# A change to a kernel

A Trainium2 kernel in raw Bass. Each change is traced through the code before it is run; then its result is given, and at the end why.

## The inputs

The reference program's inputs, by name, type and shape:

~~~text
x: float32 [8, 256, 128]
ctx_768: float32 [8, 256, 96]
L0_xattn_W_Q: float32 [128, 128]
L0_xattn_W_K: float32 [96, 128]
L0_xattn_W_V: float32 [96, 128]
L0_xattn_W_O: float32 [128, 128]
L0_xattn_ln_lat_g: float32 [128]
L0_xattn_ln_lat_b: float32 [128]
L0_xattn_ln_in_g: float32 [96]
L0_xattn_ln_in_b: float32 [96]
L0_ffn_W_r: float32 [128, 128]
L0_ffn_W_k: float32 [128, 128]
L0_ffn_W_v: float32 [128, 128]
L0_ffn_mu_r: float32 [128]
L0_ffn_mu_k: float32 [128]
L1_xattn_Wq: float32 [128, 128]
L1_xattn_bq: float32 [128]
L1_xattn_Wk: float32 [96, 128]
L1_xattn_bk: float32 [128]
L1_xattn_Wv: float32 [96, 128]
L1_xattn_bv: float32 [128]
L1_xattn_W1: float32 [128, 256]
L1_xattn_b1: float32 [256]
L1_xattn_W2: float32 [256, 128]
L1_xattn_b2: float32 [128]
L1_ffn_router_w: float32 [8, 128]
L1_ffn_w_gate: float32 [8, 256, 128]
L1_ffn_w_up: float32 [8, 256, 128]
L1_ffn_w_down: float32 [8, 128, 256]
L2_xattn_Wq: float32 [128, 128]
L2_xattn_bq: float32 [128]
L2_xattn_Wk: float32 [96, 128]
L2_xattn_bk: float32 [128]
L2_xattn_Wv: float32 [96, 128]
L2_xattn_bv: float32 [128]
L2_xattn_Wo: float32 [128, 128]
L2_xattn_bo: float32 [128]
L2_ffn_ln_g: float32 [128]
L2_ffn_ln_b: float32 [128]
L2_ffn_rW: float32 [128, 8]
L2_ffn_rb: float32 [8]
L2_ffn_W1: float32 [8, 128, 256]
L2_ffn_b1: float32 [8, 256]
L2_ffn_W2: float32 [8, 256, 128]
L2_ffn_b2: float32 [8, 128]
L3_xattn_ln1_g: float32 [128]
L3_xattn_ln1_b: float32 [128]
L3_xattn_ln2_g: float32 [96]
L3_xattn_ln2_b: float32 [96]
L3_xattn_Wq: float32 [128, 128]
L3_xattn_bq: float32 [128]
L3_xattn_Wk: float32 [96, 128]
L3_xattn_bk: float32 [128]
L3_xattn_Wv: float32 [96, 128]
L3_xattn_bv: float32 [128]
L3_xattn_Wo: float32 [128, 128]
L3_xattn_bo: float32 [128]
L3_ffn_gate_w: float32 [8, 128]
L3_ffn_w1: float32 [8, 128, 128]
L3_ffn_w2: float32 [8, 128, 128]
L3_ffn_w3: float32 [8, 128, 128]
L3_ffn_w1s: float32 [1, 128, 128]
L3_ffn_w2s: float32 [1, 128, 128]
L3_ffn_w3s: float32 [1, 128, 128]
~~~

## The kernel

This version passes the check below. Parts that the changes do not touch are left out, as marked.

~~~python
from contextlib import ExitStack
import math
import concourse.bass as bass
from concourse import mybir
import numpy as np
F32 = mybir.dt.float32
BF16 = mybir.dt.bfloat16
I32 = mybir.dt.int32
ALU = mybir.AluOpType
ACT = mybir.ActivationFunctionType
AX = mybir.AxisListType.X
P = 128
B = 8
T = 256
D = 128
C = 96
NT = B * T // P
EPS = 1e-5
NBLK = 4
BLK = B * T // NBLK
BT = BLK // P
# ... lines 22 to 30 left out
PACKS = {
    "consts": [("ident", 128), ("index", 8), ("upper", 128), ("iota", 128), ("earlier", 64), ("fulls", 8)],
# ... lines 33 to 39 left out
    "att3": [("wq", 128), ("wk", 128), ("wv", 128), ("bq", 1), ("bk", 1), ("bv", 128), ("wo", 128), ("bo", 128),
# ... lines 41 to 49 left out
SORTED = ("moe1", "moe3")
EXPERT = {"moe1": 768, "moe3": 384}
PART = {"moe1": (range(0, 8), range(8, NT)), "moe3": (range(0, 6), range(6, 12), range(12, NT))}
NORMED = {"moe1": (range(0, 8), range(8, 14), range(14, NT)), "moe3": PART["moe3"]}
# ... lines 54 to 57 left out
TILES = {s: tuple(part_tiles(tiles) for tiles in PART[s]) for s in SORTED}
PART_AT = {s: tuple(sum(TILES[s][:g]) for g in range(len(PART[s]))) for s in SORTED}
ALL_TILES = {s: sum(TILES[s]) for s in SORTED}
MOST_TILES = max(ALL_TILES.values())
MOST_TOKENS = max(len(tiles) for s in SORTED for tiles in PART[s])
# ... lines 63 to 65 left out
SORT_STEPS = {"stats": ((-1, 3), (2, 3)), "rstd": ((-1, 4), (2, 4)), "norm": ((-1, 8), (2, 6)), "logits": (-1, 15),
              "top": (0, 1), "exp": (0, 2), "first": (0, 4), "second": (0, 6), "mark": (0, 8), "rank": (0, 9),
              "place": (0, 11), "weigh": (1, 12), "load": (2, 6)}
TURN_STEPS = ((-1, 10), (-1, 12), (2, 13), (2, 15))
TURNED_STEPS = ((-1, 11), (-1, 13), (3, 0), (3, 1))
SEND_FROM = 14
ZERO_STEPS = range(-14, -2)
# ... lines 73 to 84 stand in the diff
IN_FLIGHT = 3
REGISTERS = 3
SEND_TILE = 5
FETCH_TILE = 25
ROW_BEATS = {8: [1, 2, 3, 4, 4, 5, 5, 6], 16: [1 + u for u in range(16)]}
# ... lines 90 to 99 left out
MIX_BEATS = {"stats": (5, 5), "rstd": (6, 6), "norm": (7, 10), "turn": (3, 5), "turned": (4, 6), "rk": (6, 10), "gate": (7, 11),
             "gated": (5, 6), "mixed": (6, 7)}
CHAIN = ("turn", "finish", "turn_o", "ot", "proj", "hid", "proj2", "residual")
CHAIN_BEATS = {8: (1, 2, 4, 5, 6, None, None, 7), 16: (1, 2, 4, 5, 6, 7, 9, 10)}
H = HEADS
PER_BATCH = {s: (1, 8) for s in ATT}
PER_MIX = {"ffn0": (1, 8)}
ALL_ATT = {s: (1, 8) for s in (*ATT, "att3")}
AT_ONCE = ("moe1", "moe2", "att3", "moe3")
GROUPS = {s: PART[s] if s in SORTED else (range(0, NT - BT), range(NT - BT, NT)) for s in ("moe1", "moe2", "att3", "moe3")}
# ... lines 110 to 112 left out
PER_PART = {s: (len(PART[s]), 1) for s in SORTED}
CHUNKED = {s: (len(CHUNKS[s]), 1) for s in SORTED}
EVENTS = {
# ... lines 116 to 120 left out
    "zt_psum": {**PER_BATCH, **{s: (4, 1) for s in AT_ONCE}, **CHUNKED, "att3": (8, 1)},
    "zt_ready": {**PER_BATCH, **{s: (4, 1) for s in AT_ONCE}, **CHUNKED, "att3": (8, 1)},
    "x_plus": {"moe2": (2, 1)},
    "x_updated": {**ALL_ATT, "moe2": (8, 4), "moe3": (1, 4)},
    "joined": {s: (NT, 1) for s in SORTED},
# ... lines 126 to 133 left out
    "xb_ready": {s: (1, 8) for s in ("att1", "att2", "att3")},
# ... lines 135 to 164 left out
    "s_psum": {"att3": (1, 8)},
    "smax_ready": {"att3": (1, 8)},
    "nbias_ready": {"att3": (1, 8)},
    "p_ready": {"att3": (1, 8)},
    "rden_ready": {"att3": (1, 8)},
    "pt_psum": {"att3": (1, 8)},
    "pt_ready": {"att3": (1, 8)},
    "pv_psum": {"att3": (1, 8)},
    "logits_psum": {s: (len(GROUPS[s]), 1) for s in MOE},
    "route_steps": {s: (n, 1) for s, n in ROUTE_STEPS.items()},
    "route_exp_in": {s: (len(GROUPS[s]), 1) for s in MOE},
    "route_exp": {s: (len(GROUPS[s]), 1) for s in MOE},
# ... lines 177 to 221 left out
def build(nc, args, out):
    counts = Counts()
    done = counts.done
    with ExitStack() as ctx:
# ... lines 226 to 299 left out
        shared_gate, shared_h = (stack[2][:, :, :, :].rearrange("p h a t -> p (h a t)").bitcast(F32)
# ... lines 301 to 312 left out
        place = sb("place", [P, 2, MOST_TOKENS])
# ... lines 314 to 336 left out
        gathered = [nc.dram_tensor(f"gathered_{g}", (TILES["moe1"][g] * P, D), F32, kind="Internal").ap() for g in range(2)]
        averaged = {(s, g): nc.dram_tensor(f"outputs_{s}_{g}", (TILES[s][g] * P, D), F32, kind="Internal").ap()
                    for s in SORTED for g in range(len(PART[s]))}
# ... lines 340 to 348 left out
        def max_chain(link):
            return lambda s: [row_beats(s)[-1] + MAX_CHAIN[H[s]]["split turn copy".split().index(link)]]
        def head_number(s, a, u):
            return B * sum(H[t] for t in ATT[:ATT.index(s)]) + a * H[s] + u
# ... lines 353 to 358 left out
        def buf(s, b):
            return (B * ATT.index(s) + b) % 3
# ... lines 361 to 375 left out
        def due(flow, step, u, role, beats):
            tail, total = step[0], B * len(FLOWS[flow])
            lag, at = "pmad".index(role), 0
# ... lines 379 to 391 left out
        def chain(link):
            def beats(s):
                k = CHAIN_BEATS[H[s]][CHAIN.index(link)]
# ... lines 395 to 421 left out
        def turn_event(s, i):
            return 4 if s == "att3" and i == 3 else i
        def context_event(i):
            return 4 + i if i else 3
# ... lines 426 to 432 stand in the diff
            n = B * ATT.index(s) + b - back
            return (ATT[n // B], n % B) if n >= 0 else None
        def valid(b):
            return 0 <= b < B
        def wait(eng, name, stage, b, k=None):
            value = done(name, stage, b, k)
            if isinstance(value, int) and value <= 0:
                return
            eng.wait_ge(sem[name], value)
        def before(stage):
            names = [s for s in STAGES if s != "ffn0"]
            return names[names.index(stage) - 1] if names.index(stage) else None
        def after(stage):
            return STAGES[STAGES.index(stage) + 1]
        def wait_x(eng, stage):
            prev = before(stage)
            if prev:
                eng.wait_ge(sem["x_updated"], done("x_updated", prev, 99))
        def uses(s, b):
            return [st for st in ATT for i in range(B)
                    if buf(st, i) == buf(s, b) and (ATT.index(st), i) <= (ATT.index(s), b)]
# ... lines 454 to 459 left out
        def part_of(s, j):
            return [g for g in range(len(PART[s])) if j >= PART_AT[s][g]][-1]
        def table_of(s, g):
            return gathered[g % 2]
        def serial(s, j):
            return sum(ALL_TILES[t] for t in SORTED[:SORTED.index(s)]) + j
        def ring(s, j, n):
            return serial(s, j) % n, 16 * (serial(s, j) // n + 1)
        def loads_of(s):
            heads, j = [], 0
            while j < ALL_TILES[s]:
                alone = j + 1 in (*PART_AT[s], ALL_TILES[s]) or serial(s, j) % AHEAD == AHEAD - 1
# ... lines 472 to 474 left out
        def arrival(s, j):
            head = [h for h, _ in loads_of(s) if h <= j][-1]
            i = serial(s, head) % AHEAD
            same = [h for t in SORTED[:SORTED.index(s) + 1] for h, _ in loads_of(t)
                    if serial(t, h) % AHEAD == i and serial(t, h) <= serial(s, head)]
            return i, 16 * len(same)
        def sending(s, t, k):
            n = (SORTED.index(s) * NT + t) * 2 + k
            return n % IN_FLIGHT, 16 * (n // IN_FLIGHT + 1)
        def sends_of(s, t, i):
            return 16 * len(range(i, (SORTED.index(s) * NT + t) * 2, IN_FLIGHT))
        def fetched(s, t, k):
            n = (SORTED.index(s) * NT + t) * 2 + k
            return n % BACK, 16 * (n // BACK + 1)
        def wait_outputs(eng, s, g):
            for j in range(PART_AT[s][g] + TILES[s][g] - KEPT, PART_AT[s][g] + TILES[s][g]):
# ... lines 491 to 498 left out
        def _(sp):
# ... lines 500 to 510 left out
            for s in ("moe1", "att2", "att3"):
                sp.dma_start(pack[s][:, 0:cols[s]], args[s]).then_inc(loaded[s], 16)
            def load_tile(s, j):
                g, (i, landed) = part_of(s, j), ring(s, j, AHEAD)
                if j == PART_AT[s][g]:
# ... lines 516 to 520 left out
                if j + n > AHEAD:
                    wait(sp, "taken_psum", s, 0, j + n - 1 - AHEAD)
                at = (j - PART_AT[s][g]) * P
                sp.dma_start(taken[:, i:i + n, :], table_of(s, g)[at:at + n * P, :].rearrange("(n p) d -> p n d", p=P))\
                    .then_inc(taken_in[i], 16)
            def clear_rows(n):
                s = "moe1"
                count = ALL_TILES[s] // len(ZERO_STEPS) + 1
                for g in range(len(PART[s])):
# ... lines 530 to 580 left out
            sp.wait_ge(sem["x_updated"], done("x_updated", "moe2", 99))
            sp.dma_start(pack["moe3"][:, 0:cols["moe3"]], args["moe3"]).then_inc(loaded["moe3"], 16)
            pass_tiles("moe3")
            for blk in range(NBLK):
                wait(sp, "x_updated", "moe3", blk)
                wait(sp, "joined", "moe3", 0, (blk + 1) * BT - 1)
                sp.dma_start(out.rearrange("(n p) d -> p n d", p=P)[:, blk * BT:(blk + 1) * BT, :],
                             x_sb[:, blk * BT:(blk + 1) * BT, :]).then_inc(stored, 16)
            sp.wait_ge(stored, 16 * NBLK)
        @block.vector
        def _(dve):
# ... lines 592 to 599 left out
            def take_stats(s, n, context):
# ... lines 601 to 603 left out
                if s == "att2":
                    wait(dve, "joined", before(s), 0, 2 * n + 1)
# ... lines 606 to 631 left out
            def stats_all(s, g, tiles):
                if tiles[-1] == NT - 1:
                    wait_x(dve, s)
                elif before(s) in MOE:
                    wait(dve, "x_updated", before(s), tiles[-1] // BT, E - 1)
                else:
                    wait(dve, "x_updated", before(s), tiles[-1] // 2)
# ... lines 639 to 648 left out
            def apply_all(s, g, tiles):
                wait(dve, "moments_ready", s, 0, g)
                wait(dve, "rstd_ready", s, 0, g)
                wait(dve, "zt_psum", before(s), 99)
                for t in tiles:
                    last = dve.tensor_scalar(z[:, t, :], x_sb[:, t, :], moments[:, t, 0:1], rstd[:, 0, t:t + 1],
                                             ALU.subtract, ALU.mult)
                    if t in [chunk[-1] for chunk in chunks_of(s)]:
                        last.then_inc(sem["z_ready"], 1)
            def plus_norm(s, g):
                tiles = GROUPS[s][g]
                wait(dve, "zt_psum", s, 0, tiles[-1] // BT)
# ... lines 661 to 676 left out
            def residual(s, d):
# ... lines 678 to 682 left out
                dve.tensor_tensor(x_sb[:, 2 * d:2 * d + 2, :],
                                  ps[:, ND, 2 * D:4 * D].rearrange("p (t c) -> p t c", t=2), base, ALU.add)\
                    .then_inc(sem["x_updated"], 1)
# ... lines 686 to 788 left out
            def mix_take_stats(f):
                s = "ffn0"
                wait(dve, "x_updated", "att0", f)
# ... lines 792 to 817 left out
            def batch_stats(b, last_of=None):
                wait(dve, "x_updated", "att3", b)
# ... lines 820 to 824 left out
            def single_head():
# ... lines 826 to 829 left out
                for step in range(B + 2):
# ... lines 831 to 865 left out
                    if valid(d):
                        wait(dve, "proj_psum", s, d)
                        wait(dve, "xb_ready", s, d)
                        dve.tensor_tensor(x_sb[:, 2 * d:2 * d + 2, :], ps[:, 6, 0:2 * D].rearrange("p (t c) -> p t c", t=2),
                                          xb[:, :, :], ALU.add).then_inc(sem["x_updated"], 1)
# ... lines 871 to 895 left out
            def route_logits(s, g):
                chain, over, idx, lgg, rtg, rsg, wg = router_of(s, g)
                lp = logits_at(s, GROUPS[s][g]).rearrange("p (n e) -> p n e", e=E)
                wait(dve, "logits_psum", s, 0, g)
                if s == "moe2":
                    rb = par(s, "rb").unsqueeze(1).to_broadcast([P, len(GROUPS[s][g]), E])
                    chain(dve.tensor_tensor(lgg, lp, rb, ALU.add))
                else:
                    chain(dve.tensor_copy(lgg, lp))
                chain(dve.tensor_reduce(rsg[0], lgg, AX, ALU.max))
                dve.tensor_tensor(rtg[0], lgg, over(rsg[0]), ALU.subtract).then_inc(sem["route_exp_in"], 1)
            def route_pick(s, g, rounds=(0, 1), piece=None):
                chain, over, idx, e_all, rtg, rsg, wg = router_of(s, g)
                for r in rounds:
                    src = e_all if r == 0 else rtg[0]
                    if piece != 1:
                        if r == 0:
                            wait(dve, "route_exp", s, 0, g)
                            chain(dve.tensor_reduce(rsg[0], e_all, AX, ALU.add))
                            chain(dve.reciprocal(rsg[3], rsg[0]))
                        chain(dve.tensor_reduce(rsg[1], src, AX, ALU.max))
                        chain(dve.tensor_tensor(rtg[1], src, over(rsg[1]), ALU.is_equal))
                    if piece != 0:
                        chain(dve.tensor_tensor(rtg[1], rtg[1], idx, ALU.mult))
                        chain(dve.tensor_reduce(rsg[2], rtg[1], AX, ALU.min))
                        chain(dve.tensor_tensor(rtg[2 - r], over(rsg[2]), idx, ALU.is_equal))
                        if r == 0:
                            chain(dve.scalar_tensor_tensor(out=rtg[0], in0=rtg[2], scalar=-2.0, in1=e_all,
                                                           op0=ALU.mult, op1=ALU.add))
            def route_weights(s, g):
                chain, over, idx, e_all, rtg, rsg, wg = router_of(s, g)
                chain(dve.tensor_tensor(rtg[2], rtg[2], rtg[1], ALU.add))
                chain(dve.tensor_tensor(rtg[2], rtg[2], e_all, ALU.mult))
                if s == "moe3":
                    dve.tensor_tensor(wg, rtg[2], over(rsg[3]), ALU.mult).then_inc(sem["weights_ready"], 1)
                else:
                    chain(dve.tensor_tensor(rtg[2], rtg[2], over(rsg[3]), ALU.mult))
                    chain(dve.tensor_reduce(rsg[0], rtg[2], AX, ALU.add))
                    if s == "moe2":
                        chain(dve.tensor_scalar(rsg[0], rsg[0], 1e-8, None, ALU.max))
                    chain(dve.reciprocal(rsg[1], rsg[0]))
                    dve.tensor_tensor(wg, rtg[2], over(rsg[1]), ALU.mult).then_inc(sem["weights_ready"], 1)
                assert s in SORTED or steps_taken[s] == (g + 1) * ROUTE_STEPS[s] // 2
                assert s in SORTED or steps_taken["moe1"] == ROUTE_STEPS["moe1"], steps_taken
                wait(dve, "weights_ready", s, 0, g)
            def mark_picks(s, g):
                chain, over, idx, e_all, rtg, rsg, wg = router_of(s, g)
                if g:
                    wait(dve, "ranks_psum", s, 0, g - 1)
                n = len(GROUPS[s][g])
                dve.tensor_copy(picks[:, 0, 0:n, :], rtg[2])
                dve.tensor_tensor(picks16[:, 0:n, :], rtg[2], rtg[1], ALU.add).then_inc(sem["picked"], 1)
                chain(dve.tensor_copy(picks[:, 1, 0:n, :], rtg[1]))
            def place_tokens(s, g, part):
                chain, over, idx, e_all, rtg, rsg, wg = router_of(s, g)
                tiles, at = GROUPS[s][g], lists_of(s)
                n, ts = len(tiles), slice(tiles[0], tiles[-1] + 1)
# ... lines 953 to 956 left out
                ends = flat(at, 2048 + 320, TILES[s][g], E)
                ended = flat(at, 2048 + 560, TILES[s][g])
                if part == 0:
# ... lines 960 to 968 left out
                if part == 1:
# ... lines 970 to 972 left out
                    chain(dve.tensor_reduce(place[:, :, 0:n], each, AX, ALU.add))
                    dve.tensor_copy(placed[:, :, ts], place[:, :, 0:n]).then_inc(sem["placed_ready"], 1)
                if part == 2:
                    chain(dve.tensor_tensor(each, picked, wg.unsqueeze(1).to_broadcast([P, 2, n, E]), ALU.mult))
                    chain(dve.tensor_reduce(share[:, :, ts], each, AX, ALU.add))
                if part == 3:
                    chain(dve.tensor_tensor(full[:, 2, :], full[:, 0, :], full[:, 1, :], ALU.add))
                    chain(dve.tensor_tensor(ends, full[:, 2, :].unsqueeze(1).to_broadcast([P, TILES[s][g], E]),
                                            par("consts", "iota")[:, 0:TILES[s][g]].unsqueeze(2).to_broadcast([P, TILES[s][g], E]),
                                            ALU.is_le))
                    chain(dve.tensor_reduce(ended, ends, AX, ALU.add))
                    dve.tensor_scalar(expert_at[:, PART_AT[s][g]:PART_AT[s][g] + TILES[s][g]], ended, float(E - 1), float(EXPERT[s]),
                                      ALU.min, ALU.mult).then_inc(sem["experts_ready"], 1)
            def scale_rows(s, g):
                tiles = GROUPS[s][g]
                ts = slice(tiles[0], tiles[-1] + 1)
                for k in range(2):
                    last = dve.tensor_tensor(rows_of[:, k, ts, :], z[:, ts, :],
                                             share[:, k, ts].unsqueeze(2).to_broadcast([P, len(tiles), D]), ALU.mult)
                last.then_inc(sem["rows_scaled"], 1)
            def join_outputs(s, t):
                for k in range(2):
# ... lines 995 to 1001 stand in the diff
                        last = dve.scalar_tensor_tensor(out=x_sb[:, t, :], in0=back[:, n, :], scalar=share[:, k, t:t + 1],
                                                        in1=x_sb[:, t, :], op0=ALU.mult, op1=ALU.add)
                    if k == 0:
                        router_of(s, 0)[0](last)
                last.then_inc(sem["joined"], 1)
            def beside_tile(s, j):
                at = SORT_BEATS
                if j == at["top"]:
                    route_logits(s, 1)
                if j in at["first"]:
                    route_pick(s, 1, (0,), at["first"].index(j))
                if j == at["second"][0]:
                    route_pick(s, 1, (1,))
                if j == at["mark"]:
                    mark_picks(s, 1)
                if j == at["weigh"]:
                    route_weights(s, 1)
                if j in at["place"]:
                    place_tokens(s, 1, at["place"].index(j))
                if j == at["place"][2]:
                    place_tokens(s, 1, 3)
                if j in JOIN_TILES:
                    join_outputs(s, JOIN_TILES.index(j))
# ... lines 1025 to 1069 stand in the diff
                assert steps_taken[s] == ROUTE_STEPS[s], steps_taken
            def multiply_shared(s, blk):
                wait(dve, "shared_gate", s, blk)
                dve.tensor_tensor(shared_h[:, blk, :], ps[:, shared_banks(blk)[1], :], shared_gate[:, blk, :], ALU.mult)\
# ... lines 1074 to 1079 stand in the diff
            def beside_last_tiles(e):
                first = EARLY[0]
                if e == 0:
                    dve.wait_ge(loaded[first], 16)
                    take_stats(first, 0, False)
# ... lines 1085 to 1088 left out
            def sorted_tiles(s):
                tiles, w = ALL_TILES[s], EXPERT[s] // 3
                for j in range(-2, tiles + 1):
                    if 0 <= j + 1 < tiles:
                        i = (j + 1) % 2
                        dve.wait_ge(sem["gate_done"], done("gate_done", s, 0, j + 1))
                        dve.wait_ge(sem["ht_psum"], done("ht_psum", s, 0, j - 1)) if j >= 1 else None
                        dve.tensor_tensor(hidden[:, i, 0:w], ps[:, i, w:2 * w], gate_of[:, i, 0:w], ALU.mult)\
                            .then_inc(sem["h_ready"], 1)
                    if 0 <= j - 1:
                        i, landed = ring(s, j - 1, KEPT)
                        dve.wait_ge(sem["y_psum"], done("y_psum", s, 0, j - 1))
                        if landed > 16:
                            dve.wait_ge(y_out[i], landed - 16)
                        dve.tensor_copy(y_kept[:, i, :], ps[:, 4, 0:D]).then_inc(sem["y_ready"], 1)
                    beside_tile(s, j) if s == "moe1" else beside_late_tile(s, j)
            def add_bias_of_block(i):
                s = "moe2"
                wait(dve, "bias_psum", s, 0, i)
                wait(dve, "x_updated", s, 0, i + 2)
                xs = x_sb[:, i * BT:(i + 1) * BT, :]
                dve.tensor_tensor(xs, xs, ps[:, 6, :].rearrange("p (t c) -> p t c", t=BT), ALU.add)\
                    .then_inc(sem["bias_added"], 1)
                wait(dve, "bias_added", s, 0, i)
            def beside_first_block(s, e):
                if e == 1:
                    plus_norm(s, 1)
                    route_logits(s, 1)
                if e == 3:
                    route_pick(s, 1)
                if e == 4:
                    route_weights(s, 1)
                if s == "moe2" and e >= 4:
                    add_bias_of_block(e - 4)
            def add_y(s, blk, e):
                wait(dve, "y_psum", s, blk, e)
                wait(dve, "x_updated", s, blk, e - 1)
                for t in range(BT):
                    xt = x_sb[:, bass.ds(blk * BT + t, 1), :].rearrange("p a d -> p (a d)")
                    w = weights[:, bass.ds(blk * BT + t, 1), e:e + 1].rearrange("p a d -> p (a d)")
                    last = dve.scalar_tensor_tensor(out=xt, in0=ps[:, 4 + e % 2, t * D:(t + 1) * D],
                                                    scalar=w, in1=xt, op0=ALU.mult, op1=ALU.add)
                last.then_inc(sem["x_updated"], 1)
            def block_of(s, blk, first=False, final=False):
                for e in range(E):
                    if first and e == 0:
                        route_logits(s, 0)
                        route_pick(s, 0)
                        route_weights(s, 0)
# ... lines 1138 to 1143 left out
                    if final and s == "moe2" and e == 1:
                        stats_all("att3", 0, GROUPS["att3"][0])
                    if final and s == "moe2" and e == 3:
                        apply_all("att3", 0, GROUPS["att3"][0])
            def experts(s):
                dve.wait_ge(loaded[s], 16)
                if s == "moe1":
                    stats_all(s, len(NORMED[s]) - 1, NORMED[s][-1])
                    apply_all(s, len(NORMED[s]) - 1, NORMED[s][-1])
                    sorted_tiles(s)
# ... lines 1154 to 1158 left out
                apply_all(s, 1, GROUPS[s][1])
                plus_norm(s, 0)
                block_of(s, 0, True)
                with dve.Fori(1, NBLK - 1) as blk:
                    block_of(s, blk)
                block_of(s, NBLK - 1, final=True)
                add_y(s, NBLK - 1, E - 1)
            for s in STAGES:
# ... lines 1167 to 1170 left out
                elif s == "att3":
# ... lines 1172 to 1175 left out
        def _(pool):
            pool.wait_ge(const_ready, 1)
            def make_rstd_all(s, g, tiles):
                wait(pool, "moments_ready", s, 0, g)
                wait(pool, "z_ready", before(s), 99)
                wait(pool, "x_plus", "moe2", 99) if s == "att3" else None
# ... lines 1182 to 1205 left out
            def add_bias(s, d):
                wait(pool, "mixed", "ffn0", 99) if s == "att1" and d == B - 1 else None
                wait(pool, "x_updated", s, d - 1)
                wait(pool, "joined", "moe1", 0, 2 * d + 1) if s == "att2" else None
# ... lines 1210 to 1296 left out
            def send_row(s, g, t, k):
# ... lines 1298 to 1301 left out
                    wait(pool, "placed_ready", s, 0, g)
                if landed > 16:
                    pool.wait_ge(sent[i], landed - 16)
                if s == "moe3":
# ... lines 1306 to 1312 stand in the diff
                    done_heads = SEND_FROM + 2 * n - COL_BEAT[16]
                    wait(pool, "cols_psum", "att" + s[3:], B - 2 + done_heads // 16, done_heads % 16)
                at = bass.IndirectOffsetOnAxis(ap=placed[:, k, t:t + 1], axis=0)
                row = rows_of[:, k, t, :] if s == "moe3" else z[:, t, :]
                pool.indirect_dma_start(table_of(s, g), at, row, None).then_inc(sent[i], 16)
            def fetch_output(s, t, k):
                g = [t in tiles for tiles in GROUPS[s]].index(True)
# ... lines 1320 to 1322 left out
                if landed > 16:
                    at = 2 * (t - BACK // 2) + k
                    wait(pool, "joined", s, 0, at // 2)
# ... lines 1326 to 1329 left out
                if s == "moe3" and LATE_FETCHES[g] is not None:
                    at = LATE_FETCHES[g] + 2 * (t - GROUPS[s][g][0]) + k
                    wait(pool, "taken_psum", s, 0, min(at, ALL_TILES[s] - 1))
                if s == "moe1" and t < 2 * FETCHED_EARLY:
                    wait(pool, "taken_psum", s, 0, min(FETCH_TILE + 2 * t + k, ALL_TILES[s] - 1))
                at = bass.IndirectOffsetOnAxis(ap=placed[:, k, t:t + 1], axis=0)
                pool.indirect_dma_start(back[:, n, :], None, averaged[s, g], at).then_inc(back_in[n], 16)
            def sorted_tiles(s):
                make_rstd_all(s, len(NORMED[s]) - 1, NORMED[s][-1])
                for t in GROUPS[s][1]:
                    for k in range(2):
                        send_row(s, 1, t, k)
                for t in range(2 * FETCHED_EARLY):
                    for k in range(2):
                        fetch_output(s, t, k)
                    if t == 5:
                        make_rstd(EARLY[0], 0, False)
            def late_parts(s):
# ... lines 1348 to 1350 left out
                make_rstd_all(s, 2, PART[s][2])
# ... lines 1352 to 1358 left out
            for s in STAGES:
# ... lines 1360 to 1364 left out
                if s == "moe1":
                    sorted_tiles(s)
# ... lines 1367 to 1370 left out
                else:
                    make_rstd_all(s, 0, GROUPS[s][0])
                    make_rstd_all(s, 1, GROUPS[s][1])
                    for d in range(B):
                        if d == B // 2:
                            make_rstd_all("moe3", 0, PART["moe3"][0])
                        if d == B - 1:
                            make_rstd_all("moe3", 1, PART["moe3"][1])
                        add_bias(s, d)
        @block.scalar
        def _(act):
            act.wait_ge(const_ready, 1)
            def copy_turned(s, p):
# ... lines 1384 to 1386 left out
                if s == "att0":
                    wait(act, "v_psum", s, p - 1)
                    nc.scalar.activation(dst, ps[:, TURN, 0:T], ACT.Identity, bias=par(s, "xb"), scale=par(s, "xg"))
                    last = nc.scalar.activation(ct[:, 0, :], ps[0:C, TURN, T:2 * T], ACT.Identity, bias=par(s, "cb", C),
                                                scale=par(s, "cg", C))
# ... lines 1392 to 1394 left out
            def copy_all(s, chunks=range(4)):
                if chunks[0] == 0:
                    act.wait_ge(loaded[s], 16)
                for i in chunks:
                    wait(act, "zt_psum", s, 0, turn_event(s, i))
                    if s in MOE:
                        wait(act, "qk_psum", before(s), chunks_of(s)[i][-1] // 2 if s == "moe3" else 99)
                    chunk = chunks_of(s)[i]
                    dst = zt[:, chunk[0] // 2:chunk[-1] // 2 + 1, 1:1 + T]
                    src = ps[:, turn_bank(s, i), 0:len(chunk) * P].rearrange("p (b t) -> p b t", t=T)
                    if s in ("moe2", "att3"):
                        last = nc.scalar.activation(dst, src, ACT.Identity, bias=par(s, "xb"), scale=par(s, "xg"))
                    else:
                        last = nc.scalar.activation(dst, src, ACT.Copy)
                    last.then_inc(sem["zt_ready"], 1)
# ... lines 1410 to 1413 left out
            def fill_ones(i):
                ones = stack[i][MAXROW:MAXROW + 3, :, 1, :].bitcast(F32)
                half = neghalf[MAXROW:MAXROW + 3, 0, 0:1].unsqueeze(2).to_broadcast([3, 16, T // 2])
                nc.scalar.activation(ones, half, ACT.Copy, scale=-2.0 * TWO_ONES).then_inc(maxrow_ones, 1)
            def beat(flow, step, u):
# ... lines 1419 to 1435 left out
                if u == mix_at("turned", heads) and f2 is not None:
                    wait(act, "val_psum", "ffn0", f2)
                    wait(act, "gated", "ffn0", f2 - 1)
                    nc.scalar.activation(val, ps[:, TURN, T:2 * T], ACT.Copy, scale=0.5).then_inc(sem["val_ready"], 1)
# ... lines 1440 to 1446 left out
                for st, b, h in due(flow, step, u, "a", column_beats):
                    i = slot(st, b, h)
                    scale = float(D // H[st]) ** -0.5
# ... lines 1450 to 1502 left out
            def copy_max(s, m):
                wait(act, "maxt_psum", s, m)
                if (s, m) != ("att0", 0):
                    prev_s, prev_b = (s, m - 1) if m else (ATT[ATT.index(s) - 1], B - 1)
# ... lines 1507 to 1510 left out
            def route_exp(s, g):
                ts = slice(GROUPS[s][g][0], GROUPS[s][g][-1] + 1)
                wait(act, "route_exp_in", s, 0, g)
                nc.scalar.activation(lg[:, ts, :], rt[0][:, ts, :], ACT.Exp).then_inc(sem["route_exp"], 1)
# ... lines 1515 to 1518 left out
            def beside_first_block(s, e):
                if e == 0:
                    route_exp(s, 0)
                    copy_all(s, range(3, 4))
                if e == 2:
                    route_exp(s, 1)
                if 3 <= e < 3 + NBLK:
                    copy_weights(s, e - 3)
            def single_head():
                s = "att3"
                scale = float(D) ** -0.5
                for step in range(B + 2):
                    p, m, d = step, step - 1, step - 2
                    if valid(p):
                        if p % 2 == 0:
                            wait(act, "zt_psum", s, 0, context_event(p // 2))
                            wait(act, "v_psum", s, p - 1)
                            nc.scalar.activation(ct[:, :, :], ps[0:C, 7, :].rearrange("p (b t) -> p b t", b=2),
                                                 ACT.Identity, bias=par(s, "cb", C), scale=par(s, "cg", C))\
# ... lines 1538 to 1547 left out
                    if valid(m):
                        wait(act, "smax_ready", s, m)
                        nc.scalar.activation(nbias[:, :], negmax[:, :, 0:1].rearrange("p t h -> p (t h)"), ACT.Copy,
                                             scale=scale).then_inc(sem["nbias_ready"], 1)
                        wait(act, "nbias_ready", s, m)
                        wait(act, "pt_psum", s, m - 1)
                        for t in range(2):
                            last = nc.scalar.activation(prob[:, t, :], ps[:, 2, t * T:(t + 1) * T], ACT.Exp,
                                                        bias=nbias[:, t:t + 1], scale=scale,
                                                        accum_out=den3[:, m % 2, t:t + 1])
                        last.then_inc(sem["p_ready"], 1)
                    if step == 6:
                        copy_all("moe3", range(2))
                    if step == 9:
                        copy_all("moe3", range(2, 4))
# ... lines 1563 to 1566 left out
                    if step == 0:
                        copy_all(s, range(3, 4))
                    if step == 6:
                        route_exp("moe3", 0)
# ... lines 1571 to 1579 left out
            def sorted_tiles(s):
                tiles, w = ALL_TILES[s], EXPERT[s] // 3
                for j in range(-2, tiles):
                    if 0 <= j + 2 < tiles:
                        act.wait_ge(sem["taken_psum"], done("taken_psum", s, 0, j + 2))
                        act.wait_ge(sem["up_psum"], done("up_psum", s, 0, j)) if j >= 0 else None
                        nc.scalar.activation(taken_t[:, j % 2, :], ps[:, 2, 0:P], ACT.Copy).then_inc(sem["taken_ready"], 1)
                    if 0 <= j + 1 < tiles:
                        i = (j + 1) % 2
                        act.wait_ge(sem["up_psum"], done("up_psum", s, 0, j + 1))
                        act.wait_ge(sem["h_ready"], done("h_ready", s, 0, j - 1)) if j >= 1 else None
                        nc.scalar.activation(gate_of[:, i, 0:w], ps[:, i, 0:w], ACT.Silu).then_inc(sem["gate_done"], 1)
                    if 0 <= j:
                        act.wait_ge(sem["ht_psum"], done("ht_psum", s, 0, j))
# ... lines 1594 to 1601 stand in the diff
                    if j == SORT_BEATS["exp"]:
                        route_exp(s, 1)
                    if j in EARLY_TILES:
                        beside_last_tiles(EARLY_TILES.index(j))
            def late_parts(s):
                for blk in range(SHARED_EARLY):
# ... lines 1608 to 1614 stand in the diff
                    .then_inc(sem["shared_gate"], 1)
            def block_of(s, blk, first=False, final=False):
                for e in range(E):
                    for c in range(2):
                        k = 2 * e + c
# ... lines 1620 to 1625 left out
                    if final and s == "moe2" and 5 <= e < 8:
                        copy_all("att3", range(e - 5, e - 4))
            def experts(s):
                block_of(s, 0, True)
                with act.Fori(1, NBLK - 1) as blk:
                    block_of(s, blk)
                block_of(s, NBLK - 1, final=True)
            for s in STAGES:
# ... lines 1634 to 1638 left out
                if s == "att3":
                    single_head()
                elif s == "moe1":
                    sorted_tiles(s)
# ... lines 1643 to 1647 left out
        def _(pe):
            pe.wait_ge(const_ready, 1)
            def turn(s, p):
# ... lines 1651 to 1657 left out
            def turn_all(s, chunks=range(4)):
                for i in chunks:
                    wait(pe, "z_ready", s, 0, i)
                    if i == 2 and s not in SORTED:
                        wait(pe, "zt_ready", s, 0, 0)
                    if s == "moe1" and i == 1:
                        wait(pe, "zt_ready", s, 0, 0)
                    if s == "moe3" and i in (1, 3):
                        wait(pe, "zt_ready", s, 0, i - 1)
                    for k, t in enumerate(chunks_of(s)[i]):
                        last = pe.transpose(ps[:, turn_bank(s, i), k * P:(k + 1) * P], z[:, t, :], ident)
                    last.then_inc(sem["zt_psum"], 1)
            def logits(s, g):
                pe.wait_ge(loaded[s], 16)
                wait(pe, "zt_ready", s, 0, last_chunk(s, g))
                for t in GROUPS[s][g]:
                    last = pe.matmul(logits_at(s, [t]), zt[:, t // 2, 1 + (t % 2) * P:1 + (t % 2 + 1) * P],
                                     par(s, "router"), start=True, stop=True)
                last.then_inc(sem["logits_psum"], 1)
            def turn_weights(s, i):
                wait(pe, "weights_ready", s, 0, 0 if i < NBLK - 1 else 1)
                if i and wt_bank(s, i) == wt_bank(s, i - 1):
                    wait(pe, "wt_ready", s, 0, i - 1)
                for t in range(BT):
                    last = pe.transpose(ps[0:E, wt_bank(s, i), t * P:(t + 1) * P], weights[:, i * BT + t, :], ident)
                last.then_inc(sem["wt_psum"], 1)
            def biases(s, i):
                wait(pe, "wt_ready", s, 0, i)
                wait(pe, "bias_added", s, 0, i - 1) if i else wait(pe, "zt_ready", s, 0)
                for t in range(BT):
                    last = pe.matmul(ps[:, 6, t * D:(t + 1) * D], wt[:, (i * BT + t) * P:(i * BT + t + 1) * P],
                                     par(s, "b2", E), start=True, stop=True)
                last.then_inc(sem["bias_psum"], 1)
            def beside_first_block(s, e):
                if e == 0:
                    logits(s, 0)
                    turn_all(s, range(3, 4))
                if e == 1:
                    logits(s, 1)
                if 3 <= e < 3 + NBLK:
# ... lines 1698 to 1757 left out
            def turn_averages(s, d):
                wait(pe, "nd_ready", s, d)
                wait(pe, "x_updated", s, d - 1) if d or before(s) not in SORTED else None
# ... lines 1761 to 1887 left out
            def single_head():
# ... lines 1889 to 1895 left out
                for step in range(B + 2):
# ... lines 1897 to 1940 left out
                    if step == 8:
                        rank_tokens("moe3", 0)
                    if valid(d):
                        wait(pe, "ot_ready", s, d - 1)
                        turn_o(s, d, 5)
                        wait(pe, "x_updated", s, d - 1)
                        project_o(s, d, 6)
                    if step == 0:
                        turn_all(s, range(3, 4))
                    if step == 6:
                        logits("moe3", 0)
                    if step == 9:
                        wait(pe, "placed_ready", "moe3", 0, 0)
                        logits("moe3", 1)
            def down(s, blk, e):
# ... lines 1956 to 1960 left out
                wait(pe, "x_updated", s, blk, e - 2)
                for t in range(BT):
# ... lines 1963 to 1968 left out
            def beside_last_tiles(e):
                first = EARLY[0]
                if e == 2:
                    pe.wait_ge(loaded[first], 16)
                    turn(first, 0)
                for u in EARLY_BEATS[e]:
                    beat(first, next(steps_of(first)), u)
                if e == E - 1:
                    wait(pe, "qk_ready", first, 0)
                    turn(first, 1)
            def rank_tokens(s, g):
                n = len(GROUPS[s][g])
                wait(pe, "picked", s, 0, g)
                ranks = ranks_at(s, g)
                pe.matmul(ranks[:, 0:n, :], upper16[:, :], picks16[:, 0:n, :], start=True, stop=False, skip_group_check=True)
                for back_by in range(1, n + 1):
                    last = pe.matmul(ranks[:, back_by:n + 1, :], ones16[:, :], picks16[:, 0:n + 1 - back_by, :], start=False,
                                     stop=(back_by == n), skip_group_check=True)
                last.then_inc(sem["ranks_psum"], 1)
            weights_at = {}
            def load_experts(s, tiles):
                g = part_of(s, tiles.start)
                if tiles.start == PART_AT[s][g]:
                    pe.wait_ge(sem["experts_ready"], done("experts_ready", s, 0, g))
                found = nc.values_load_multi_w_load_instructions(
                    expert_at[0:1, tiles], [mybir.EngineType.PE], min_val=0, max_val=(E - 1) * EXPERT[s],
                    skip_runtime_bounds_check_because="the program takes the smaller of it and the last expert")[1]
                weights_at.update(zip(range(tiles.start, tiles.stop), found))
            def sorted_tiles(s):
                tiles, w = ALL_TILES[s], EXPERT[s] // 3
                for j in range(-2, tiles + 2):
                    if 0 <= j + 2 < tiles:
# ... lines 2001 to 2004 left out
                        pe.transpose(ps[:, 2, 0:P], taken[:, i, :], ident).then_inc(sem["taken_psum"], 1)
                    if 0 <= j + 1 < tiles:
# ... lines 2007 to 2011 left out
                        if j + 1 + REGISTERS < tiles:
                            load_experts(s, slice(j + 1 + REGISTERS, j + 2 + REGISTERS))
# ... lines 2014 to 2019 left out
                    if 0 <= j - 1 < tiles:
                        pe.wait_ge(sem["ht_ready"], done("ht_ready", s, 0, j - 1))
                        pe.wait_ge(sem["y_ready"], done("y_ready", s, 0, j - 2)) if j >= 2 else None
                        at = weights_at[j - 1]
                        for c in range(w // P):
                            last = pe.matmul(ps[:, 4, 0:D], turned[:, (j - 1) % 2, c * P:(c + 1) * P],
                                             par(s, "experts")[:, bass.ds(at + (2 * w + c * D), D)], start=(c == 0),
# ... lines 2027 to 2035 stand in the diff
                    if j == SORT_BEATS["logits"]:
                        logits(s, 1)
                    if j == SORT_BEATS["rank"]:
                        rank_tokens(s, 1)
# ... lines 2040 to 2061 stand in the diff
                rhs = zt[:, 2 * blk:2 * blk + 2, 1:1 + T]
                pe.matmul(ps[:, shared_banks(blk)[0], :], w1, rhs, start=True, stop=True)
                pe.matmul(ps[:, shared_banks(blk)[1], :], w3, rhs, start=True, stop=True).then_inc(sem["shared_psum"], 1)
            def close_shared(s, blk):
                wait(pe, "shared_h", s, blk)
                for t in range(BT):
                    last = pe.matmul(ps[:, shared_banks(blk)[2], t * D:(t + 1) * D], shared_h[:, blk, t * P:(t + 1) * P],
                                     par(s, "shared")[:, 2 * P:3 * P], start=True, stop=True)
                last.then_inc(sem["shared_y"], 1)
            def block_of(s, blk, first=False, final=False):
                for e in range(E):
# ... lines 2073 to 2085 left out
                    if final and s == "moe2" and 4 <= e < 7:
                        turn_all("att3", range(e - 4, e - 3))
            def experts(s):
                block_of(s, 0, True)
                with pe.Fori(1, NBLK - 1) as blk:
                    block_of(s, blk)
                block_of(s, NBLK - 1, final=True)
                down(s, NBLK - 1, E - 1)
            for s in STAGES:
# ... lines 2095 to 2103 left out
                elif s == "att3":
                    single_head()
                elif s == "moe1":
                    sorted_tiles(s)
# ... lines 2108 to 2111 left out
def columns(inputs):
    f = {k: np.asarray(a) for k, a in inputs.items()}
# ... lines 2114 to 2134 left out
    got["consts"] = {"ident": np.eye(P, dtype=np.float32), "index": row(np.arange(E, dtype=np.float32) - E),
# ... lines 2136 to 2167 left out
    for s, names in PACKS.items():
        a = np.zeros((P, sum(w for _, w in names)), np.float32)
        at = 0
        for name, w in names:
            part = got[s][name]
# ... lines 2173 to 2190 left out
~~~

## The check

Each version is built for the chip and then run in the instruction-level simulator with its race detector on. The run must end, and the outputs must be finite and agree with the reference within bounds. A version can fail by a data race, a semaphore race, a deadlock, NaN or inf, wrong values, a read of memory that it has not written, or a refusal by the build. The simulator fills memory that was never written with NaN and refuses most reads of bytes that still belong to an earlier tile.

## Change 1, to the kernel above

~~~diff
--- before.py
+++ after.py
@@ -73,12 +73,13 @@
 ZEROINGS = len(ZERO_STEPS) + 1
 SORT_BEATS = {"turn": -1, "logits": 0, "top": 1, "exp": 1, "first": (2, 3), "second": (4, 4), "mark": 5, "rank": 5,
               "place": (6, 7, 9), "weigh": 8}
-LATE_BEATS = {"turn": 1, "logits": 2, "top": 3, "exp": 3, "first": (4, 5), "second": (6, 7), "mark": 8, "rank": 8,
-              "place": (10, 11), "weigh": 12, "scale": 13, "load": 14}
-SHARED_EARLY = 3
-LATE_JOINS = {28: 0, 30: 1, 32: 2, 34: 3, 36: 4, 38: 5, 47: 6, 49: 7, 51: 8}
-LATE_SENDS = (None, 2, 15)
-LATE_FETCHES = (23, 42, None)
+LATE_BEATS = {1: {"first": (0, 1), "second": (2, 3), "mark": 4, "rank": 4, "weigh": 5, "place": (6, 7), "scale": 8, "load": 9},
+              2: {"norm": 9, "turn": 10, "logits": 11, "top": 12, "exp": 12, "first": (13, 14), "second": (15, 16), "mark": 17,
+                  "rank": 17, "weigh": 18, "place": (19, 20), "scale": 21, "load": 22}}
+LATE_JOINS = {34: 0, 36: 1, 38: 2, 40: 3, 42: 4, 44: 5, 47: 6, 49: 7, 51: 8}
+LATE_SENDS = (None, 10, 23)
+LATE_FETCHES = (28, 42, None)
+SHARED_EARLY = 2
 EARLY_TILES = (33, 34, 36, 37, 39, 41, 43, 45)
 JOIN_TILES = (30, 31, 33, 34, 35, 37, 39, 40)
 FETCHED_EARLY = 4
@@ -426,7 +427,7 @@
         def wt_bank(s, i):
             return SIDE
         def shared_banks(blk):
-            return (0, 1, 6) if blk == 1 else (2, 3, 4)
+            return (0, 1, 6) if blk % 2 else (2, 3, 4)
         def mix_at(what, heads):
             return MIX_BEATS[what][heads == 16]
         def batch_before(s, b, back):
@@ -995,7 +996,7 @@
                     n, landed = fetched(s, t, k)
                     dve.wait_ge(back_in[n], landed)
                     if s == "moe3" and k == 0:
-                        wait(dve, "x_updated", s, t // BT)
+                        wait(dve, "x_updated", s, t // BT) if t // BT < SHARED_EARLY or t >= len(LATE_JOINS) else None
                     if s == "moe3":
                         last = dve.tensor_tensor(x_sb[:, t, :], back[:, n, :], x_sb[:, t, :], ALU.add)
                     else:
@@ -1025,45 +1026,39 @@
                 if j in EARLY_TILES:
                     beside_last_tiles(EARLY_TILES.index(j))
             def beside_late_tile(s, j):
-                at, g = LATE_BEATS, len(PART[s]) - 1
-                if j == at["top"]:
-                    route_logits(s, g)
-                if j in at["first"]:
-                    route_pick(s, g, (0,), at["first"].index(j))
-                if j in at["second"]:
-                    route_pick(s, g, (1,), at["second"].index(j))
-                if j == at["mark"]:
-                    mark_picks(s, g)
-                if j in at["place"]:
-                    place_tokens(s, g, at["place"].index(j))
-                if j == at["weigh"]:
-                    route_weights(s, g)
-                if j == at["scale"]:
-                    place_tokens(s, g, 2)
-                    scale_rows(s, g)
-                if j == at["load"]:
-                    place_tokens(s, g, 3)
+                for g, at in LATE_BEATS.items():
+                    if j == at.get("norm"):
+                        apply_all(s, g, PART[s][g])
+                    if j == at.get("top"):
+                        route_logits(s, g)
+                    if j in at["first"]:
+                        route_pick(s, g, (0,), at["first"].index(j))
+                    if j in at["second"]:
+                        route_pick(s, g, (1,), at["second"].index(j))
+                    if j == at["mark"]:
+                        mark_picks(s, g)
+                    if j == at["weigh"]:
+                        route_weights(s, g)
+                    if j in at["place"]:
+                        place_tokens(s, g, at["place"].index(j))
+                    if j == at["scale"]:
+                        place_tokens(s, g, 2)
+                        scale_rows(s, g)
+                    if j == at["load"]:
+                        place_tokens(s, g, 3)
                 if j in LATE_JOINS:
                     join_outputs(s, LATE_JOINS[j])
             def late_parts(s):
                 batch_stats(B - 1, 2)
                 multiply_shared(s, 0)
+                multiply_shared(s, 1)
                 route_logits(s, 1)
-                multiply_shared(s, 1)
                 add_shared(s, 0)
-                route_pick(s, 1)
-                mark_picks(s, 1)
+                add_shared(s, 1)
+                sorted_tiles(s)
                 multiply_shared(s, 2)
-                add_shared(s, 1)
-                route_weights(s, 1)
-                for part in range(3):
-                    place_tokens(s, 1, part)
-                scale_rows(s, 1)
+                multiply_shared(s, 3)
                 add_shared(s, 2)
-                place_tokens(s, 1, 3)
-                apply_all(s, 2, PART[s][2])
-                sorted_tiles(s)
-                multiply_shared(s, 3)
                 add_shared(s, 3)
                 for t in range(len(LATE_JOINS), NT):
                     join_outputs(s, t)
@@ -1074,6 +1069,8 @@
                     .then_inc(sem["shared_h"], 1)
             def add_shared(s, blk):
                 wait(dve, "shared_y", s, blk)
+                early = min((blk + 1) * BT, len(LATE_JOINS)) - 1
+                wait(dve, "joined", s, 0, early) if blk >= SHARED_EARLY and early >= blk * BT else None
                 xs = x_sb[:, blk * BT:(blk + 1) * BT, :]
                 dve.tensor_tensor(xs, xs, ps[:, shared_banks(blk)[2], :].rearrange("p (t c) -> p t c", t=BT), ALU.add)\
                     .then_inc(sem["x_updated"], 1)
@@ -1306,7 +1303,7 @@
                     if n == 0:
                         wait(pool, "rows_scaled", s, 0, g)
                     if g:
-                        wait(pool, "taken_psum", s, 0, max(LATE_SENDS[g] + n, (TILES[s][0] - 1) * (g - 1)))
+                        wait(pool, "taken_psum", s, 0, min(LATE_SENDS[g] + n, PART_AT[s][g] - 2))
                 elif g:
                     wait(pool, "taken_psum", s, 0, SEND_TILE + n)
                 else:
@@ -1594,8 +1591,8 @@
                         act.wait_ge(sem["y_psum"], done("y_psum", s, 0, j - 2)) if j >= 2 else None
                         nc.scalar.activation(turned[:, j % 2, 0:w], ps[:, 3, 0:w], ACT.Copy).then_inc(sem["ht_ready"], 1)
                     if s == "moe3":
-                        copy_all(s, range(4, 5)) if j == LATE_BEATS["turn"] else None
-                        route_exp(s, len(PART[s]) - 1) if j == LATE_BEATS["exp"] else None
+                        copy_all(s, range(4, 5)) if j == LATE_BEATS[2]["turn"] else None
+                        route_exp(s, 2) if j == LATE_BEATS[2]["exp"] else None
                         continue
                     if j == SORT_BEATS["turn"]:
                         copy_all(s, [len(CHUNKS[s]) - 1])
@@ -1608,7 +1605,8 @@
                     silu_shared(s, blk)
                     route_exp(s, 1) if blk == 0 else None
                 sorted_tiles(s)
-                silu_shared(s, 3)
+                for blk in range(SHARED_EARLY, NBLK):
+                    silu_shared(s, blk)
             def silu_shared(s, blk):
                 wait(act, "shared_psum", s, blk)
                 nc.scalar.activation(shared_gate[:, blk, :], ps[:, shared_banks(blk)[0], :], ACT.Silu)\
@@ -2027,9 +2025,10 @@
                                              stop=(c == w // P - 1))
                         last.then_inc(sem["y_psum"], 1)
                     if s == "moe3":
-                        turn_all(s, range(4, 5)) if j == LATE_BEATS["turn"] else None
-                        logits(s, len(PART[s]) - 1) if j == LATE_BEATS["logits"] else None
-                        rank_tokens(s, len(PART[s]) - 1) if j == LATE_BEATS["rank"] else None
+                        turn_all(s, range(4, 5)) if j == LATE_BEATS[2]["turn"] else None
+                        logits(s, 2) if j == LATE_BEATS[2]["logits"] else None
+                        for g in LATE_BEATS:
+                            rank_tokens(s, g) if j == LATE_BEATS[g]["rank"] else None
                         continue
                     if j == SORT_BEATS["turn"]:
                         turn_all(s, [len(CHUNKS[s]) - 1])
@@ -2040,22 +2039,18 @@
                     if j in EARLY_TILES:
                         beside_last_tiles(EARLY_TILES.index(j))
             def late_parts(s):
-                for blk in range(SHARED_EARLY):
-                    if blk == 1:
-                        wait(pe, "x_updated", "att3", B - 1)
-                    if blk == 2:
-                        wait(pe, "shared_h", s, 0)
-                    open_shared(s, blk)
-                    if blk:
-                        close_shared(s, blk - 1)
-                rank_tokens(s, 1)
+                open_shared(s, 0)
+                wait(pe, "x_updated", "att3", B - 1)
+                open_shared(s, 1)
+                close_shared(s, 0)
+                close_shared(s, 1)
+                load_experts(s, slice(0, REGISTERS))
                 wait(pe, "x_updated", s, 0)
-                close_shared(s, 2)
-                load_experts(s, slice(0, REGISTERS))
-                wait(pe, "x_updated", s, 2)
                 sorted_tiles(s)
                 wait(pe, "y_ready", s, 0)
+                open_shared(s, 2)
                 open_shared(s, 3)
+                close_shared(s, 2)
                 close_shared(s, 3)
             def open_shared(s, blk):
                 w1, w3 = (par(s, "shared")[:, i * P:(i + 1) * P] for i in range(2))
~~~

### Trace

1. Hunks in order.
   - Constants: `LATE_BEATS` becomes a dict per group (1 and 2). `LATE_JOINS`, `LATE_SENDS` and `LATE_FETCHES` move, and `SHARED_EARLY` goes from 3 to 2.
   - `shared_banks`: block 3 now takes PSUM banks (0, 1, 6).
   - `join_outputs`: the `x_updated` wait becomes conditional.
   - Vector `beside_late_tile` / `late_parts`: group 1 routing moves into the tile loop, shared block 2 moves behind it, and `multiply_shared(s, 1)` moves ahead of `route_logits(s, 1)`.
   - `add_shared`: a `joined` wait is added.
   - Pool `send_row`: a new `taken_psum` index.
   - Scalar `sorted_tiles` / `late_parts`: new keys, and a loop for blocks 2 and 3.
   - Tensor `sorted_tiles` / `late_parts`: ranks for both groups, with the shared blocks regrouped.

2. `shared_banks`. Block 0 has (2, 3, 4), block 1 has (0, 1, 6), block 2 has (2, 3, 4) and block 3 has (0, 1, 6). Do blocks 0 and 1 clash when open together? Their banks are disjoint. `open_shared(s, 1)` follows `wait(pe, "x_updated", "att3", B - 1)`, which covers the bank 6 read by the last residual of `single_head`. Blocks 2 and 3 open after `wait(pe, "y_ready", s, 0)`; with no `k` it appears to stand for the whole stage, and the body of `done` is left out. Nothing is found here.

3. Bank reuse on entry to `sorted_tiles` on the tensor engine. The removed waits are `shared_h` 0 (before the old block 2), `x_updated` 0 (now moved) and `x_updated` 2. Tiles use banks 0 to 4. Banks 2 and 3 of block 0 and banks 0 and 1 of block 1 are read by `silu_shared` and `multiply_shared`. `close_shared(s, 0)` and `close_shared(s, 1)` each begin with `wait(pe, "shared_h", s, blk)`, which follows the multiply, itself behind the silu. Bank 4 is read by `add_shared(s, 0)`, and `wait(pe, "x_updated", s, 0)` stands before `sorted_tiles(s)`. Bank 6 is read by `add_shared(s, 1)`. Its next writer printed for this stage is `close_shared(s, 3)`, whose `shared_h` 3 comes from the vector queue after `add_shared(s, 1)` has been waited out or issued. The place of the rank and logits banks is in left-out lines, so that one stays open.

4. `joined` and `x_updated`. `LATE_JOINS` holds tokens 0 to 8. With 4 tiles per block, tokens 0 to 7 wait for `x_updated` of block 0 or 1. Token 8 belongs to block 2, is below 9 and skips the wait. Is its add then unordered against `add_shared(s, 2)` on the same rows? `early = min(12, 9) - 1 = 8`, and 8 >= 8, so `wait(dve, "joined", s, 0, early)` runs first. For block 3, `early` is 8, below 12, so there is no wait, and no tile of 12 to 15 has been joined yet. Tokens from 9 on wait for `x_updated` again. The order holds both ways.

5. Sends. For group 1 the index is `min(10 + n, PART_AT[s][1] - 2)`. Could a send wait on a tile that itself needs that send? The cap names a tile of the earlier part, and the first tile that needs the rows is `PART_AT[s][1]`, two tiles later. Group 2 is capped in the same way. No cycle arises from these lines.

6. Vector beats. Group 1 has no "norm", "top" or "exp" key, and `.get` returns None for those, so `route_logits(s, 1)` comes only from `late_parts`. Group 2 normalises at j = 9, the tensor engine turns at 10, logits are at 11, and route logits and exp at 12. The vector work at j = 9 needs `y_psum` 8, which the tensor engine issues at j = 9 before its own j = 10 turn. The order fits.

7. Now the heads of the three `late_parts` routines, run by hand. The vector queue now reads: `batch_stats`, `multiply_shared(s, 0)`, `multiply_shared(s, 1)`, `route_logits(s, 1)`. The scalar queue reads `for blk in range(SHARED_EARLY): silu_shared(s, blk)` followed by `route_exp(s, 1) if blk == 0 else None`. With two trips that gives silu 0, exp of group 1, silu 1.

8. First trip. The tensor engine opens block 0 and raises `shared_psum`. Scalar runs silu 0 and raises `shared_gate` for block 0. Vector's `wait(dve, "shared_gate", s, 0)` passes and it writes `shared_h` 0. Scalar then reaches `route_exp(s, 1)`, which begins with `wait(act, "route_exp_in", s, 0, 1)`.

9. Who raises `route_exp_in` for group 1? Only the last instruction of `route_logits(s, 1)`: `dve.tensor_tensor(rtg[0], lgg, over(rsg[0]), ALU.subtract).then_inc(sem["route_exp_in"], 1)`. On the vector queue that stands behind `multiply_shared(s, 1)`, whose first line is `wait(dve, "shared_gate", s, blk)` with blk = 1.

10. Who raises `shared_gate` for block 1? `silu_shared(s, 1)`, on scalar's second trip, behind `route_exp(s, 1)`. Vector therefore waits for scalar's silu 1, while scalar, ahead of silu 1, waits for vector's `route_logits(s, 1)`. Could either queue step past its wait? The Trainium skill's page on PSUM says the ScalarE and VectorE queues are strict FIFO, so a later instruction cannot run ahead.

11. Could another increment free it? The event tables give `route_exp_in` one increment per group of each MoE stage, and group 0 of moe3 supplies only the first. A surplus `shared_gate` would have to come from the other blocks, but silu 2 and 3 stand even later, after scalar's `sorted_tiles`. Before the change, vector's `route_logits(s, 1)` stood between `multiply_shared(s, 0)` and `multiply_shared(s, 1)`, which matched scalar's order. The diff moves the vector side, while the scalar line `route_exp(s, 1) if blk == 0 else None` stays.

12. The tensor engine cannot help either. It opens block 1, closes block 0, then stops in `close_shared(s, 1)` on `shared_h` 1, which vector never writes. Pool and the sync queue then stall behind them.

13. Weighing. The two-engine cycle is certain on every schedule and is met at the start of moe3's late part, before any moved tile beat runs. The bank 6 question of step 3 lies beside or after it and rests on left-out lines. The forecast is a deadlock: scalar on `route_exp_in` for group 1, vector on `shared_gate` for block 1.

Verdict before the run: it deadlocks (chance of passing: 3 in 100).

### Result

The version deadlocked.

~~~text
DeadlockException: Deadlock detected!
simulate(): machine quiescent with 39 timeline(s) still parked — deadlock:
  core 0 I-13901: parked on SemWait { wait: SyncWait { sync_type: semaphore, id: 185, ant_name: Some("shared_h"), wait_mode: sem_ge_imm, wait_value: Some(2), wait_reg: None }, receive_overhead_ns: 29 }
  core 0 I-3650: parked on SemWait { wait: SyncWait { sync_type: semaphore, id: 184, ant_name: Some("shared_gate"), wait_mode: sem_ge_imm, wait_value: Some(2), wait_reg: None }, receive_overhead_ns: 7 }
[cut]
~~~

## Trying a fix

Step 10 found it: I-3650, parked on `shared_gate` at 2, is `multiply_shared(s, 1)`; I-13901, on `shared_h` at 2, is `close_shared(s, 1)`. The cut message shows no `route_exp_in`. Restoring vector order also keeps `route_logits(s, 1)` before bank 6's next write.

~~~diff
--- before.py
+++ after.py
@@ -1052,6 +1052,6 @@
                 batch_stats(B - 1, 2)
                 multiply_shared(s, 0)
+                route_logits(s, 1)
                 multiply_shared(s, 1)
-                route_logits(s, 1)
                 add_shared(s, 0)
                 add_shared(s, 1)
~~~

Vector raises `route_exp_in` for group 1 after its first multiply, so scalar passes `route_exp(s, 1)` and reaches `silu_shared(s, 1)`, which feeds the second multiply. No count changes. The remaining risk is a fault that the deadlock hid: the moved group 1 ranks, the left-out order of pool's sends and fetches, or scratch shared with the tile pass. The printed waits look ordered, so a pass is likely. Chance of passing: 84 in 100.

The patched version passed the check.

The run confirms that the cycle is gone and that none of the risks named in the forecast fails the check; the patched version was not run on a chip. The patch cures the fault with the waits kept. It gives up one part of the change, `multiply_shared(s, 1)` ahead of `route_logits(s, 1)`. Scalar's `route_exp(s, 1) if blk == 0 else None` is the other place: following silu 1 instead would also break this cycle. That rests on left-out lines: with the vector order of the change, `close_shared(s, 1)` may write bank 6 before `route_logits(s, 1)` has read its logits, whose bank is not printed.

## Why change 1 failed

A wait may not stand, on its in-order queue, ahead of the increment that its partner needs before the partner can raise the awaited count. The rule comes from the code's waits together with the strict FIFO queues that the Trainium skill's PSUM page gives ScalarE and VectorE. Before the change, vector's `route_logits(s, 1)` between its two multiplies protected these lines. A chip would hang on the same cycle (not run).

The trace in hindsight. The forecast was right, by the true cause; steps 7 to 11 decided it by laying the scalar and vector queues side by side, and they hold. Steps 9 and 12 named the two waits that the message prints. Step 2 (`y_ready` without `k`), step 3 (banks of ranks and logits) and step 5 (the tile loads) rested partly on left-out lines. The patched version keeps the lines that they examine, so its pass clears them for the check only. It restores the place of `route_logits(s, 1)`, so it does not show whether the logits bank is safe under the order of the change. Step 3's bank 6 doubt was left open, not named as a fault.

To carry over. When calls are reordered on one engine's queue, write out the matching call order on each partner engine and check that no wait stands ahead of the increment that the partner needs in order to reach its own.
